# A change to a kernel

A Trainium2 kernel in Tile for eight cores. Each change is traced through the code before it is run; then its result is given, and at the end why.

## The inputs

From the reference program:

~~~python
kernel_name = 'mk_adaln_ffn_d2_seqx_r8_b6a31a'
~~~

The reference program's inputs, by name, type and shape, before any split over the cores:

~~~text
x: bfloat16 [8, 128, 128]
cond_1024: bfloat16 [8, 128]
L0_cond_Wx: bfloat16 [128, 128]
L0_cond_Wh: bfloat16 [128, 128]
L0_cond_b: bfloat16 [128]
L0_ffn_Wg: bfloat16 [16, 128]
L0_ffn_W1: bfloat16 [16, 128, 128]
L0_ffn_b1: bfloat16 [16, 128]
L0_ffn_W2: bfloat16 [16, 128, 128]
L0_ffn_b2: bfloat16 [16, 128]
L0_ffn_W3: bfloat16 [16, 128, 128]
L0_ffn_b3: bfloat16 [16, 128]
L1_cond_weight: bfloat16 [128, 128]
L1_ffn_W1: bfloat16 [512, 128]
L1_ffn_b1: bfloat16 [512]
L1_ffn_W2: bfloat16 [128, 512]
L1_ffn_b2: bfloat16 [128]
~~~

## The kernel

This version passes the check below.

~~~python
import concourse.bass as bass
import concourse.tile as tile
from concourse import mybir
from concourse.masks import make_identity
BF = mybir.dt.bfloat16
F16 = mybir.dt.float16
F32 = mybir.dt.float32
I16 = mybir.dt.int16
I32 = mybir.dt.int32
ACTF = mybir.ActivationFunctionType
ALU = mybir.AluOpType
AX = mybir.AxisListType
ET = mybir.EngineType
T = 128
D = 128
E = 16
H = 512
NCH = 4
CW = T // NCH
NA = 5
NP = 15
NI = 12
KL = NP + NI
KM = 21
TOL_LAST = 2.0 ** -12
TOL_MOE = 2.0 ** -9
def input_shard_spec():
    allc = ("core_a", "core_b", "hbm")
    return {"x": (allc, None, None), "cond_1024": (allc, None)}
def kernel(tc, ins, outs):
    nc = tc.nc
    sb = tc.tile_pool(name="sb", bufs=1)
    ps = tc.tile_pool(name="ps", bufs=1, space=bass.MemoryType.PSUM)
    with sb as sb, ps as ps:
        with tc.manual_schedule(engines={ET.PE, ET.Activation, ET.DVE, ET.SP, ET.Pool}):
            Kernel(tc, nc, ins, outs[0], sb, ps).run()
class Kernel:
    def __init__(self, tc, nc, ins, out, sb, ps):
        self.tc, self.nc, self.ins, self.out, self.sb, self.ps = tc, nc, ins, out, sb, ps
        self.bg = []
        self.npe = 0
        self.fbank = None
        self.credit = dict(PE=0.0, ACT=0.0, DVE=0.0)
    def bank(self, i, shape, dt, name):
        return self.ps.tile(shape, dt, tag=f"b{i}", name=name)
    def t(self, shape, dt, name):
        return self.sb.tile(shape, dt, name=name, tag=name.rstrip("_"))
    def add(self, eng, cost, fn):
        self.bg.append((eng, cost, fn))
    def gap(self, n):
        self.bg.extend([("GAP", 0, None)] * n)
    def slot(self, pe=0.0, act=0.0, dve=0.0):
        c = self.credit
        for e, v in (("PE", pe), ("ACT", act), ("DVE", dve)):
            c[e] = min(c[e] + v, 250.0 if e != "PE" else 110.0)
        while self.bg:
            eng, cost, fn = self.bg[0]
            if eng == "GAP":
                self.bg.pop(0)
                return
            if eng != "POOL":
                if c[eng] <= 0:
                    return
                c[eng] -= cost
            self.bg.pop(0)
            self.npe += eng == "PE"
            fn()
    def fill(self, q, n=128):
        if self.fbank is not None:
            self.nc.tensor.matmul(self.fbank[:, 0:n], lhsT=self.ident[:], rhs=self.onesb[:, 0:n], start=True, stop=True)
            return
        self.nc.tensor.matmul(self.B[q][:, 0:4, :], lhsT=self.onesb[:], rhs=self.zer[:].rearrange("p (a b) -> p a b", b=CW), start=False, stop=True, skip_group_check=True)
    def flush(self):
        while self.bg:
            eng, cost, fn = self.bg.pop(0)
            if fn is not None:
                fn()
    def run(self):
        nc = self.nc
        self.loads()
        self.recur()
        self.check()
        self.moe(True)
        self.gather(True)
        with self.tc.If(self.okv < 2 * D):
            self.redo()
            self.gather(False)
    def loads(self):
        nc, ins, t = self.nc, self.ins, self.t
        sync, act, gp = nc.sync, nc.scalar, nc.gpsimd
        self.xn = t([T, D], BF, "xn")
        sync.dma_start(out=self.xn[:], in_=ins["x"][0])
        self.brow = t([1, D], BF, "brow")
        act.dma_start(out=self.brow[:], in_=ins["L0_cond_b"].rearrange("(o d) -> o d", o=1))
        self.wx = t([D, D], BF, "wx")
        sync.dma_start(out=self.wx[:], in_=ins["L0_cond_Wx"][:, :])
        self.wh = t([D, D], BF, "wh")
        act.dma_start(out=self.wh[:], in_=ins["L0_cond_Wh"][:, :])
        act.preload_act_table_set("silu_and_others")
        self.ident = t([128, 128], BF, "ident")
        make_identity(nc, self.ident[:])
        self.condc = t([D, 1], BF, "condc")
        gp.dma_start(out=self.condc[:], in_=ins["cond_1024"].rearrange("o d -> d o"))
        self.zer = t([128, 128], BF, "zer")
        nc.vector.memset(self.zer[:], 0.0)
        self.ones1 = t([1, 128], BF, "ones1")
        nc.vector.memset(self.ones1[:], 1.0)
        self.hb = [t([D, T + 1], F16, f"hb{i}") for i in range(2)]
        self.dl = [t([D, T + 1], F16, f"dl{i}") for i in range(4)]
        for a in self.hb + self.dl:
            nc.vector.memset(a[:, 0:1], 0.0)
        self.onesb = t([128, 128], BF, "onesb")
        nc.vector.memset(self.onesb[:], 1.0)
        self.g12 = t([T, 12], F32, "g12")
        gp.memset(self.g12[:], 1e30)
        self.m20 = t([T, 20], F32, "m20")
        gp.memset(self.m20[:], 1e30)
        self.gg = t([T, H + 2], F32, "gg")
        gp.memset(self.gg[:, H:H + 2], 1e-5)
        self.v1T = t([128, H], BF, "v1T")
        sync.dma_start_transpose(out=self.v1T[:], in_=ins["L1_ffn_W1"][:, :])
        self.cw = t([D, D], BF, "cw")
        gp.dma_start(out=self.cw[:], in_=ins["L1_cond_weight"][:, :])
        self.v2n = t([D, H], BF, "v2n")
        sync.dma_start(out=self.v2n[:], in_=ins["L1_ffn_W2"][:, :])
        self.b1n = t([128, 128], BF, "b1n")
        self.b3n = t([128, 128], BF, "b3n")
        for a, nm in ((self.b1n, "L0_ffn_b1"), (self.b3n, "L0_ffn_b3")):
            gp.memset(a[:], 0.0)
            sync.dma_start(out=a[0:E, :], in_=ins[nm][:, :])
        self.w1T = t([128, E, 128], BF, "w1T")
        self.w3T = t([128, E, 128], BF, "w3T")
        self.w2T = t([128, E, 128], BF, "w2T")
        self.wgT = t([D, E], BF, "wgT")
        for dst, nm in ((self.w1T, "L0_ffn_W1"), (self.w3T, "L0_ffn_W3"), (self.w2T, "L0_ffn_W2")):
            sync.dma_start_transpose(out=dst[:].rearrange("p e b -> p (e b)"), in_=ins[nm].rearrange("e a b -> (e a) b"))
        sync.dma_start_transpose(out=self.wgT[:], in_=ins["L0_ffn_Wg"][:, :])
        self.b2n = t([E, 128], BF, "b2n")
        sync.dma_start(out=self.b2n[:], in_=ins["L0_ffn_b2"][:, :])
        self.c1b = t([128, H], BF, "c1b")
        sync.dma_start(out=self.c1b[:], in_=ins["L1_ffn_b1"].rearrange("(o h) -> o h", o=1).broadcast_to([128, H]))
        self.c2b = t([128, D], BF, "c2b")
        sync.dma_start(out=self.c2b[:], in_=ins["L1_ffn_b2"].rearrange("(o h) -> o h", o=1).broadcast_to([128, D]))
    def recur(self):
        nc, t, bank = self.nc, self.t, self.bank
        wx, wh = self.wx, self.wh
        self.xT = xT = t([D, T], BF, "xT")
        whn = t([D, D], BF, "whn")
        NB = NP - NA + 2
        NS = NA - 1
        B = self.B = [bank(4 + q, [D, 16, CW], F32, f"jb{q}") for q in range(NCH)]
        for q in range(NCH):
            nc.tensor.matmul(B[q][:], lhsT=self.zer[:], rhs=self.zer[:, 0:CW].unsqueeze(1).broadcast_to([128, 16, CW]), start=True, stop=True)
        xTp = bank(0, [D, T], BF, "xTp")
        nc.tensor.transpose(out=xTp[:], in_=self.xn[:], identity=self.ident[:])
        nc.vector.tensor_copy(out=xT[:], in_=xTp[:])
        xw = B[3][:, 12:16, :].rearrange("p a b -> p (a b)")
        A = [bank(q, [D, NS, CW], F32, f"ja{q}") for q in range(NCH)]
        nc.tensor.matmul(xw, lhsT=self.brow[:], rhs=self.ones1[:], start=False, stop=True, skip_group_check=True)
        for q in (1, 2, 3, 0):
            nc.tensor.matmul(A[q][:], lhsT=self.brow[:], rhs=self.ones1[:, 0:NS * CW], start=True, stop=False)
        nc.tensor.matmul(xw, lhsT=wx[:], rhs=xT[:], start=False, stop=True, skip_group_check=True)
        for q in range(NCH):
            rhs = xT[:, q * CW:(q + 1) * CW].unsqueeze(1).broadcast_to([D, NS, CW])
            nc.tensor.matmul(A[q][:], lhsT=wx[:], rhs=rhs, start=False, stop=True)
        nc.tensor.matmul(A[0][:, :, 0], lhsT=wh[:], rhs=self.condc[:].broadcast_to([D, NS]), start=False, stop=True, skip_group_check=True)
        for q in range(NCH):
            nc.scalar.activation(out=self.hb[1][:, q * CW + 1:(q + 1) * CW + 1], in_=xw[:, q * CW:(q + 1) * CW], func=ACTF.Tanh)
        for q in range(NCH):
            nc.vector.tensor_copy(out=B[q][:, 0:NB, :], in_=xw[:, q * CW:(q + 1) * CW].unsqueeze(1).broadcast_to([D, NB, CW]))
        nc.vector.tensor_scalar(out=whn[:], in0=wh[:], scalar1=-1.0, scalar2=None, op0=ALU.mult)
        self.prep()
        hb, dl = self.hb, self.dl
        for k in range(2, NP + 1):
            if k == NA + 1:
                self.fbank = bank(3, [128, 128], F32, "fbank")
            src, dst = hb[(k - 1) % 2], hb[k % 2]
            for q in range(NCH):
                pt, s = (A[q], k - 2) if k <= NA else (B[q], k - 1 - NA)
                if k == NA + 1 and q == 0:
                    nc.tensor.matmul(B[0][:, 0:NB, 0], lhsT=wh[:], rhs=self.condc[:].broadcast_to([D, NB]), start=False, stop=True, skip_group_check=True)
                if k > 1:
                    nc.tensor.matmul(pt[:, s, :], lhsT=wh[:], rhs=src[:, q * CW:(q + 1) * CW], start=False, stop=True, skip_group_check=True)
                nc.scalar.activation(out=dst[:, q * CW + 1:(q + 1) * CW + 1], in_=pt[:, s, :], func=ACTF.Tanh)
                if k > NA:
                    n = self.npe
                    self.slot(pe=90, act=35, dve=119)
                    if self.npe == n:
                        self.fill(q, 96)
        H0 = hb[NP % 2]
        self.H0 = H0
        self.hm = t([D, T], F16, "hm")
        t32 = [[t([D, CW], F32, f"t32_{i}{q}") for q in range(NCH)] for i in range(2)]
        self.experts(True)
        for k in range(NP + 1, KL + 1):
            j = k - NP - 1
            for q in range(NCH):
                z = B[q][:, NB - 2 + j % 2, :]
                if j < 2:
                    nc.tensor.matmul(z, lhsT=wh[:], rhs=H0[:, q * CW:(q + 1) * CW], start=False, stop=True, skip_group_check=True)
                elif j > 2:
                    nc.tensor.matmul(z, lhsT=whn[:], rhs=dl[(k - 3) % 4][:, q * CW:(q + 1) * CW], start=False, stop=True, skip_group_check=True)
                if j > 0:
                    nc.tensor.matmul(z, lhsT=wh[:], rhs=dl[(k - 1) % 4][:, q * CW:(q + 1) * CW], start=False, stop=True, skip_group_check=True)
                tt = t32[k % 2][q]
                nc.scalar.activation(out=tt[:], in_=z, func=ACTF.Tanh)
                nc.vector.tensor_tensor(out=dl[k % 4][:, q * CW + 1:(q + 1) * CW + 1], in0=tt[:], in1=H0[:, q * CW + 1:(q + 1) * CW + 1], op=ALU.subtract)
                if k == KM and q == NCH - 1:
                    nc.gpsimd.tensor_tensor(out=self.hm[:], in0=H0[:, 1:T + 1], in1=dl[k % 4][:, 1:T + 1], op=ALU.add)
                    self.gap(7)
                    self.experts(False)
                if j >= 1:
                    n = self.npe
                    self.slot(pe=120, act=85, dve=70)
                    if self.npe == n:
                        self.fill((q + 1) % NCH)
        self.dK, self.dP = dl[KL % 4], dl[(KL - 1) % 4]
    def check(self):
        gp, t = self.nc.gpsimd, self.t
        H0, dK = self.H0[:, 1:T + 1], self.dK[:, 1:T + 1]
        c1 = t([D, T], F32, "c1")
        c2 = t([D, T], F32, "c2")
        self.ok = t([D, 2, T], BF, "ok")
        gp.tensor_tensor(out=c1[:], in0=dK, in1=self.dP[:, 1:T + 1], op=ALU.subtract)
        gp.tensor_tensor(out=c2[:], in0=self.hm[:], in1=H0, op=ALU.subtract)
        gp.tensor_tensor(out=c2[:], in0=c2[:], in1=dK, op=ALU.subtract)
        for i, (c, tol) in enumerate(((c1, TOL_LAST), (c2, TOL_MOE))):
            gp.tensor_tensor(out=c[:], in0=c[:], in1=c[:], op=ALU.mult)
            gp.tensor_scalar(out=self.ok[:, i, :], in0=c[:], scalar1=tol * tol, scalar2=None, op0=ALU.is_le)
    def redo(self):
        nc, t, bank = self.nc, self.t, self.bank
        H0, dK = self.H0, self.dK
        f32 = t([D, T], F32, "f32")
        def base():
            z = bank(0, [D, T], F32, "zf")
            nc.tensor.matmul(z[:], lhsT=self.brow[:], rhs=self.ones1[:], start=True, stop=False)
            nc.tensor.matmul(z[:], lhsT=self.wx[:], rhs=self.xT[:], start=False, stop=False)
            nc.tensor.matmul(z[:], lhsT=self.wh[:], rhs=H0[:, 0:T], start=False, stop=True)
            nc.tensor.matmul(z[:, 0:1], lhsT=self.wh[:], rhs=self.condc[:], start=False, stop=True, skip_group_check=True)
            return z
        with self.tc.For_i(0, T):
            z = base()
            nc.scalar.activation(out=H0[:, 1:T + 1], in_=z[:], func=ACTF.Tanh)
        nc.vector.memset(dK[:], 0.0)
        with self.tc.For_i(0, T):
            z = base()
            nc.tensor.matmul(z[:], lhsT=self.wh[:], rhs=dK[:, 0:T], start=False, stop=True, skip_group_check=True)
            nc.scalar.activation(out=f32[:], in_=z[:], func=ACTF.Tanh)
            nc.vector.tensor_tensor(out=dK[:, 1:T + 1], in0=f32[:], in1=H0[:, 1:T + 1], op=ALU.subtract)
        nc.vector.tensor_tensor(out=self.hm[:], in0=H0[:, 1:T + 1], in1=dK[:, 1:T + 1], op=ALU.add)
        self.moe(False)
    def prep(self):
        nc, t, bank = self.nc, self.t, self.bank
        scale = 1.0 / (128.0 ** 0.5)
        ys = t([D, 1], F32, "ys")
        pr = t([D, D], F32, "pr")
        prs = t([D, D], BF, "prs")
        self.cwm = t([D, D], BF, "cwm")
        nc.gpsimd.tensor_scalar(out=ys[:], in0=self.condc[:], scalar1=scale, scalar2=None, op0=ALU.mult)
        nc.gpsimd.tensor_scalar(out=pr[:], in0=self.cw[:], scalar1=ys[:], scalar2=None, op0=ALU.mult)
        nc.gpsimd.tensor_tensor(out=prs[:], in0=pr[:], in1=pr[:], op=ALU.mult)
        dps = [None, None]
        dc = t([D, 1], F32, "dc")
        dp = t([D, 1], F32, "dp")
        mh = t([D, 1], F32, "mh")
        nc.gpsimd.memset(mh[:], -0.5)
        dh = t([D, 1], BF, "dh")
        dhf = t([D, 1], F32, "dhf")
        dlo = t([D, 1], F32, "dlo")
        dgh = t([D, D], BF, "dgh")
        dgl = t([D, D], BF, "dgl")
        def dmm():
            dps[0] = bank(0, [D, 1], F32, "dps")
            nc.tensor.matmul(dps[0][:], lhsT=prs[:], rhs=self.onesb[:, 0:1], start=True, stop=True)
        def dbc():
            dps[1] = bank(0, [D, D], F32, "dpb")
            nc.tensor.matmul(dps[1][:], lhsT=self.onesb[:], rhs=dgh[:], start=True, stop=False)
        def dbc2():
            nc.tensor.matmul(dps[1][:], lhsT=self.onesb[:], rhs=dgl[:], start=False, stop=True)
        def dpow():
            nc.vector.tensor_scalar(out=dc[:], in0=dps[0][:], scalar1=1e-8, scalar2=None, op0=ALU.add)
            nc.gpsimd.tensor_tensor(out=dp[:], in0=dc[:], in1=mh[:], op=ALU.pow)
            nc.gpsimd.tensor_copy(out=dh[:], in_=dp[:])
            nc.gpsimd.tensor_copy(out=dhf[:], in_=dh[:])
            nc.gpsimd.tensor_tensor(out=dlo[:], in0=dp[:], in1=dhf[:], op=ALU.subtract)
            nc.gpsimd.tensor_scalar(out=dgh[:], in0=self.ident[:], scalar1=dhf[:], scalar2=None, op0=ALU.mult)
            nc.gpsimd.tensor_scalar(out=dgl[:], in0=self.ident[:], scalar1=dlo[:], scalar2=None, op0=ALU.mult)
        v = nc.vector
        srcs = (self.v1T[:], self.v2n[:])
        asum = t([128, 2], F32, "asum")
        hl = t([128, 4], BF, "hl")
        tmp = t([128, 2], F32, "tmp")
        self.ws = t([128, 2], F32, "ws")
        rw = t([128, 2], F32, "rw")
        wi = t([128, 2, H], I16, "wi")
        mp = [None]
        for i in range(2):
            self.add("DVE", 600, lambda i=i: v.tensor_reduce(out=asum[:, i:i + 1], in_=srcs[i], axis=AX.X, op=ALU.add, apply_absolute_value=True))
        self.add("DVE", 70, lambda: v.tensor_copy(out=hl[:, 0:2], in_=asum[:]))
        self.add("DVE", 70, lambda: v.tensor_tensor(out=hl[:, 2:4], in0=asum[:], in1=hl[:, 0:2], op=ALU.subtract))
        self.gap(7)
        def mm():
            mp[0] = bank(1, [128, 4], F32, "mp")
            nc.tensor.matmul(mp[0][:], lhsT=self.onesb[:], rhs=hl[:], start=True, stop=True)
        self.add("PE", 30, mm)
        self.add("PE", 30, dmm)
        self.gap(2)
        self.add("DVE", 70, lambda: v.tensor_reduce(out=tmp[:], in_=mp[0][:].rearrange("p (a b) -> p b a", b=2), axis=AX.X, op=ALU.add))
        self.add("DVE", 70, lambda: v.tensor_scalar(out=self.ws[:], in0=tmp[:], scalar1=1.0 / 65536.0, scalar2=1e-5, op0=ALU.mult, op1=ALU.max))
        self.add("DVE", 70, lambda: v.reciprocal(out=rw[:], in_=self.ws[:]))
        self.add("DVE", 70, dpow)
        for i in (1, 0):
            self.add("DVE", 200, lambda i=i: v.tensor_scalar(out=wi[:, i, 0:256], in0=srcs[i][:, 0:256], scalar1=rw[:, i:i + 1], scalar2=None, op0=ALU.mult))
            self.add("DVE", 200, lambda i=i: v.tensor_scalar(out=wi[:, i, 256:512], in0=srcs[i][:, 256:512], scalar1=rw[:, i:i + 1], scalar2=None, op0=ALU.mult))
            for h in range(2):
                self.add("DVE", 135, lambda i=i, h=h: v.tensor_scalar(out=srcs[i][:, h * 256:h * 256 + 256], in0=wi[:, i, h * 256:h * 256 + 256], scalar1=1.0, scalar2=-1.0, op0=ALU.min, op1=ALU.max))
        self.v2T = t([128, 4, D], BF, "v2T")
        vp = [None]
        for r in range(4):
            def tr(r=r):
                if r == 0:
                    vp[0] = bank(1, [128, 4, D], BF, "v2p")
                nc.tensor.transpose(out=vp[0][:, r, :], in_=self.v2n[:, r * 128:(r + 1) * 128], identity=self.ident[:])
            self.add("PE", 107, tr)
        for r in range(2):
            self.add("DVE", 200, lambda r=r: v.tensor_copy(out=self.v2T[:, 2 * r:2 * r + 2, :], in_=vp[0][:, 2 * r:2 * r + 2, :]))
        self.gap(10)
        self.add("PE", 107, dbc)
        self.add("PE", 107, dbc2)
        self.gap(3)
        self.add("DVE", 260, lambda: v.scalar_tensor_tensor(out=self.cwm[:], in0=dps[1][:], scalar=ys[:], in1=self.cw[:], op0=ALU.mult, op1=ALU.mult))
    def up(self, g, bk):
        nc = self.nc
        u = [None, None]
        self.u[g] = u
        pres, mms = [], []
        for i, (bn, w) in enumerate(((self.b1n, self.w1T), (self.b3n, self.w3T))):
            for j in range(4):
                def pre(i=i, j=j, bn=bn):
                    if j == 0:
                        if bk[i] == 3:
                            self.fbank = None
                        u[i] = self.bank(bk[i], [128, 4, T], F32, f"u{i}_{g}")
                    nc.tensor.matmul(u[i][:, j, :], lhsT=bn[:], rhs=self.ident[:, 4 * g + j:4 * g + j + 1].broadcast_to([128, T]), start=(j == 0), stop=True, skip_group_check=True)
                pres.append(pre)
                def mm(i=i, j=j, w=w):
                    nc.tensor.matmul(u[i][:, j, :], lhsT=w[:, 4 * g + j, :], rhs=self.hm[:], start=False, stop=True, skip_group_check=True)
                mms.append(mm)
        return pres, mms
    def experts(self, first):
        if first:
            self.u = [None] * 4
            self.mm01 = []
            for g in range(2):
                pres, mms = self.up(g, (2 * g, 2 * g + 1))
                self.mm01 += mms
                for f in pres:
                    self.add("PE", 75, f)
        else:
            for f in self.mm01:
                self.add("PE", 75, f)
    def moe(self, first):
        nc, t, bank = self.nc, self.t, self.bank
        v, a = nc.vector, nc.scalar
        g12, m20 = self.g12, self.m20
        if first:
            self.flush()
        else:
            for g in range(2):
                for fs in self.up(g, (2 * g, 2 * g + 1)):
                    for f in fs:
                        f()
        scp = bank(6, [T, E], F32, "scp")
        nc.tensor.matmul(scp[:], lhsT=self.H0[:, 1:T + 1], rhs=self.wgT[:], start=True, stop=False)
        nc.tensor.matmul(scp[:], lhsT=self.dK[:, 1:T + 1], rhs=self.wgT[:], start=False, stop=True)
        a1 = [t([128, 4, T], BF, f"a1_{g}") for g in range(4)]
        a2 = [t([128, 4, T], BF, f"a2_{g}") for g in range(4)]
        y = [None] * 4
        ident = self.ident
        def silu(g):
            a.activation(out=a1[g][:], in_=self.u[g][0][:], func=ACTF.Silu)
        def mul(g, j, n=1):
            v.tensor_tensor(out=a2[g][:, j:j + n, :], in0=self.u[g][1][:, j:j + n, :], in1=a1[g][:, j:j + n, :], op=ALU.mult)
        def down(g, bk):
            y[g] = bank(bk, [T, 4, D], F32, f"y_{g}")
            for j in range(4):
                nc.tensor.matmul(y[g][:, j, :], lhsT=a2[g][:, j, :], rhs=self.w2T[:, 4 * g + j, :], start=(j == 0), stop=True, skip_group_check=True)
        silu(0)
        p2, m2 = self.up(2, (4, 5))
        p3, m3 = self.up(3, (7, 6))
        for f in p2[:4] + m2[:4] + p2[4:] + m2[4:] + p3[:4] + m3[:4]:
            f()
        v.tensor_reduce(out=g12[:, 0:4], in_=scp[:].rearrange("p (g k) -> p g k", k=4), axis=AX.X, op=ALU.max)
        xg = t([T, E], F32, "xg")
        v.tensor_scalar(out=xg[:], in0=scp[:], scalar1=1e-20, scalar2=None, op0=ALU.add)
        sg = t([T, E], F32, "sg")
        a.activation(out=sg[:], in_=xg[:], func=ACTF.Silu)
        silu(1)
        g8 = t([T, 8], F32, "g8")
        v.max(out=g8[:], in_=g12[:, 0:10])
        rx = t([T, E], F32, "rx")
        v.reciprocal(out=rx[:], in_=xg[:])
        gr = t([T, 10], F32, "gr")
        v.match_replace(out=gr[:], in_to_replace=g8[:], in_values=g12[:, 0:10], imm_value=2e30)
        mul(0, 0)
        v.scalar_tensor_tensor(out=m20[:, 0:16].rearrange("p (g k) -> p g k", k=4), in0=gr[:, 0:4].unsqueeze(2).broadcast_to([T, 4, 4]), scalar=1e30,
                               in1=scp[:].rearrange("p (g k) -> p g k", k=4), op0=ALU.subtract, op1=ALU.min)
        for f in p3[4:] + m3[4:]:
            f()
        s = t([T, E], F32, "s")
        v.tensor_tensor(out=s[:], in0=sg[:], in1=rx[:], op=ALU.mult)
        mul(0, 1)
        m8 = t([T, 8], F32, "m8")
        v.max(out=m8[:], in_=m20[:])
        mul(0, 2, 2)
        down(0, 0)
        silu(2)
        silu(3)
        mr = t([T, 20], F32, "mr")
        v.match_replace(out=mr[:], in_to_replace=m8[:], in_values=m20[:], imm_value=2e30)
        mul(1, 0)
        wsel = t([T, E], F32, "wsel")
        wsum = t([T, 1], F32, "wsum")
        v.scalar_tensor_tensor(out=wsel[:], in0=mr[:, 0:16], scalar=1.5e30, in1=s[:], op0=ALU.is_ge, op1=ALU.mult, accum_out=wsum[:])
        mul(1, 1)
        wrs = t([T, 1], F32, "wrs")
        v.reciprocal(out=wrs[:], in_=wsum[:])
        mul(1, 2)
        wgt = t([T, E], F32, "wgt")
        v.tensor_scalar(out=wgt[:], in0=wsel[:], scalar1=wrs[:], scalar2=2.5, op0=ALU.mult, op1=ALU.mult)
        wgb = t([T, E], BF, "wgb")
        v.tensor_copy(out=wgb[:], in_=wgt[:])
        ysb = t([T, E, D], BF, "ysb")
        def ev_act(e):
            a.activation(out=ysb[:, e, :], in_=y[e // 4][:, e % 4, :], func=ACTF.Copy, scale=wgt[:, e:e + 1])
        def ev_dve(e, n):
            g, j = e // 4, e % 4
            v.tensor_tensor(out=ysb[:, e:e + n, :], in0=y[g][:, j:j + n, :], in1=wgt[:, e:e + n].unsqueeze(2).broadcast_to([T, n, D]), op=ALU.mult)
        def acc(es, last=False):
            for e in es:
                nc.tensor.matmul(x1a[:], lhsT=ysb[:, e, :], rhs=ident[:], start=False, stop=last and e == es[-1])
        wTp = bank(1, [E, T], BF, "wTp")
        nc.tensor.transpose(out=wTp[:], in_=wgb[:], identity=ident[:])
        wT = t([E, T], BF, "wT")
        for e in range(3):
            ev_act(e)
        a.copy(out=wT[:], in_=wTp[:])
        ev_act(3)
        mul(1, 3)
        down(1, 2)
        x1a = bank(3, [D, T], F32, "x1a")
        nc.tensor.matmul(x1a[:], lhsT=self.xn[:], rhs=ident[:], start=True, stop=False)
        mul(2, 0, 4)
        down(2, 4)
        mul(3, 0, 4)
        down(3, 7)
        nc.tensor.matmul(x1a[:], lhsT=self.b2n[:], rhs=wT[:], start=False, stop=False)
        acc((0, 1, 2, 3))
        ev_dve(4, 4)
        for e in (12, 13, 14, 15):
            ev_act(e)
        acc((4, 5, 6, 7))
        ev_dve(8, 4)
        acc((12, 13, 8, 9, 10, 11, 14, 15), last=True)
        a.preload_act_table_set("gelu_and_others")
        z = self.z = bank(0, [T, D + 1], F32, "z")
        v.memset(z[:, D:D + 1], 1e-5)
        self.x1T = t([D, T], BF, "x1T")
        v.tensor_copy(out=self.x1T[:], in_=x1a[:])
    def tail(self, cc):
        nc, t, bank = self.nc, self.t, self.bank
        v = nc.vector
        first = cc is not None
        x1T, ident, gg, z = self.x1T, self.ident, self.gg, self.z
        fb = bank(2, [128, 128], F32, "fb")
        def fill(n):
            for _ in range(n):
                nc.tensor.matmul(fb[:], lhsT=ident[:], rhs=self.onesb[:], start=True, stop=True)
        nc.tensor.matmul(z[:, 0:D], lhsT=x1T[:], rhs=self.cwm[:], start=True, stop=True)
        if first:
            cnt = bank(4, [1, T], F32, "cnt")
            for i in range(2):
                nc.tensor.matmul(cnt[:], lhsT=self.onesb[:, 0:1], rhs=self.ok[:, i, :], start=(i == 0), stop=(i == 1))
            flag = t([1, 1], F32, "flag")
        x1p = bank(1, [T, D], F32, "x1q")
        nc.tensor.matmul(x1p[:], lhsT=x1T[:], rhs=ident[:], start=True, stop=True)
        fill(10)
        am1 = t([T, 1], F32, "am1")
        v.tensor_reduce(out=am1[:], in_=z[:], axis=AX.X, op=ALU.max, apply_absolute_value=True)
        r1 = t([T, 1], F32, "r1")
        v.reciprocal(out=r1[:], in_=am1[:])
        if first:
            v.tensor_reduce(out=flag[:], in_=cnt[:], axis=AX.X, op=ALU.min)
            cc.remote_dma_broadcast_einops(self.flags[:], flag[:], remote_sem=cc.sems[0], repeat="R p f -> S p (R f)")
        al = t([T, 1], F32, "al")
        v.scalar_tensor_tensor(out=al[:], in0=am1[:], scalar=1.0 / 127.0, in1=self.ws[:, 0:1], op0=ALU.mult, op1=ALU.mult)
        zi = t([T, D], I16, "zi")
        v.tensor_scalar(out=zi[:], in0=z[:, 0:D], scalar1=r1[:], scalar2=127.0, op0=ALU.mult, op1=ALU.mult)
        xb = t([T, D], F32, "xb")
        v.tensor_tensor(out=xb[:], in0=x1p[:], in1=self.c2b[:], op=ALU.add)
        zT_ps = bank(5, [D, T], BF, "zT_ps")
        nc.tensor.transpose(out=zT_ps[:], in_=zi[:].bitcast(BF), identity=ident[:])
        fill(4)
        zqT = t([D, T], BF, "zqT")
        v.tensor_scalar(out=zqT[:], in0=zT_ps[:].bitcast(I16), scalar1=-128.0, scalar2=127.0, op0=ALU.max, op1=ALU.min)
        hh = t([T, H], F32, "hh")
        hps = []
        cut = 200
        cuts = ((0, cut), (cut, H))
        for i, (c0, c1) in enumerate(cuts):
            hp = bank(3 + i, [T, c1 - c0], F32, f"hp{i}")
            nc.tensor.matmul(hp[:], lhsT=zqT[:], rhs=self.v1T[:, c0:c1], start=True, stop=True)
            hps.append(hp)
        fill(22)
        for i, (c0, c1) in enumerate(cuts):
            v.scalar_tensor_tensor(out=hh[:, c0:c1], in0=hps[i][:], scalar=al[:], in1=self.c1b[:, c0:c1], op0=ALU.mult, op1=ALU.add)
            nc.scalar.activation(out=gg[:, c0:c1], in_=hh[:, c0:c1], func=ACTF.Gelu)
        v.tensor_reduce(out=gg[:, H:H + 1], in_=gg[:, 0:cut], axis=AX.X, op=ALU.max, apply_absolute_value=True)
        am2 = t([T, 1], F32, "am2")
        v.tensor_reduce(out=am2[:], in_=gg[:, cut:H + 2], axis=AX.X, op=ALU.max, apply_absolute_value=True)
        r2 = t([T, 1], F32, "r2")
        v.reciprocal(out=r2[:], in_=am2[:])
        be = t([T, 1], F32, "be")
        v.scalar_tensor_tensor(out=be[:], in0=am2[:], scalar=1.0 / 127.0, in1=self.ws[:, 1:2], op0=ALU.mult, op1=ALU.mult)
        gi = t([T, 4, 128], I16, "gi")
        gqT = t([128, 4, T], BF, "gqT")
        op_ = bank(5, [T, D], F32, "op")
        gT = [bank(6, [128, 2, T], BF, "gT0"), bank(7, [128, 2, T], BF, "gT1")]
        for i in range(2):
            v.tensor_scalar(out=gi[:, 2 * i:2 * i + 2, :].rearrange("p a b -> p (a b)"), in0=gg[:, 256 * i:256 * i + 256], scalar1=r2[:], scalar2=127.0, op0=ALU.mult, op1=ALU.mult)
            for r in range(2):
                nc.tensor.transpose(out=gT[i][:, r, :], in_=gi[:, 2 * i + r, :].bitcast(BF), identity=ident[:])
        for i in range(2):
            v.tensor_scalar(out=gqT[:, 2 * i:2 * i + 2, :], in0=gT[i][:].bitcast(I16), scalar1=-128.0, scalar2=127.0, op0=ALU.max, op1=ALU.min)
            for r in (2 * i, 2 * i + 1):
                nc.tensor.matmul(op_[:], lhsT=gqT[:, r, :], rhs=self.v2T[:, r, :], start=(r == 0), stop=(r == 3))
        if first:
            self.mine = t([T, D], BF, "mine")
        v.scalar_tensor_tensor(out=self.mine[:], in0=op_[:], scalar=be[:], in1=xb[:], op0=ALU.mult, op1=ALU.add)
    def gather(self, first):
        nc, tc, t = self.nc, self.tc, self.t
        if first:
            self.every = t([T, 8, D], BF, "every")
            self.flags = t([1, 8], F32, "flags")
        every, flags = self.every, self.flags
        with tc.collective(replica_groups=[list(range(8))], shared_outs=[every[:], flags[:]] if first else [every[:]], sems=2 if first else 1) as cc:
            self.tail(cc if first else None)
            inc = cc.remote_dma_broadcast_einops(every[:], self.mine[:], remote_sem=cc.sems[-1], repeat="R (a b) f -> S (R a) b f", sizes=dict(b=8))
            cc.wait_inc(cc.sems[-1], inc, acquire=[every[:]])
            if first:
                cc.wait_inc(cc.sems[0], inc, acquire=[flags[:]])
        nc.sync.dma_start(out=self.out.rearrange("r (a b) f -> (r a) b f", b=8), in_=every[:])
        if first:
            okf = t([1, 1], I32, "okf")
            nc.vector.tensor_reduce(out=okf[:], in_=flags[:], axis=AX.X, op=ALU.min)
            self.okv = nc.values_load(okf[0:1, 0:1], min_val=0, max_val=2 * D)
~~~

## The check

Each version is built for the chip and then run in the instruction-level simulator with its race detector on. The run must end, and the outputs must be finite and agree with the reference within bounds. A version can fail by a data race, a semaphore race, a deadlock, NaN or inf, wrong values, a read of memory that it has not written, or a refusal by the build. The simulator fills memory that was never written with NaN and refuses most reads of bytes that still belong to an earlier tile. Tile gives a tile its slot at its first write; tiles of one tag take their slots in the order in which the code first writes them, while other ready work may be reordered; a deadlock over slots is found when the kernel is built.

## Change 1, to the kernel above

~~~diff
--- before.py
+++ after.py
@@ -18,12 +18,13 @@
 NCH = 4
 CW = T // NCH
 NA = 5
-NP = 15
-NI = 12
+NB = 17
+NP = 21
+KR = 12
+NI = 4
 KL = NP + NI
-KM = 21
-TOL_LAST = 2.0 ** -12
-TOL_MOE = 2.0 ** -9
+TOL_LAST = 2.0 ** -10
+TOL_MOE = 2.0 ** -8
 def input_shard_spec():
     allc = ("core_a", "core_b", "hbm")
     return {"x": (allc, None, None), "cond_1024": (allc, None)}
@@ -38,11 +39,13 @@
     def __init__(self, tc, nc, ins, out, sb, ps):
         self.tc, self.nc, self.ins, self.out, self.sb, self.ps = tc, nc, ins, out, sb, ps
         self.bg = []
+        self.bg2 = []
         self.npe = 0
+        self.flip = 0
         self.fbank = None
         self.credit = dict(PE=0.0, ACT=0.0, DVE=0.0)
     def bank(self, i, shape, dt, name):
-        return self.ps.tile(shape, dt, tag=f"b{i}", name=name)
+        return self.ps.tile(shape, dt, tag=f"b{i ^ self.flip}", name=name)
     def t(self, shape, dt, name):
         return self.sb.tile(shape, dt, name=name, tag=name.rstrip("_"))
     def add(self, eng, cost, fn):
@@ -53,33 +56,36 @@
         c = self.credit
         for e, v in (("PE", pe), ("ACT", act), ("DVE", dve)):
             c[e] = min(c[e] + v, 250.0 if e != "PE" else 110.0)
-        while self.bg:
-            eng, cost, fn = self.bg[0]
-            if eng == "GAP":
-                self.bg.pop(0)
-                return
-            if eng != "POOL":
+        for bg in (self.bg, self.bg2):
+            while bg:
+                eng, cost, fn = bg[0]
+                if eng == "GAP":
+                    bg.pop(0)
+                    break
                 if c[eng] <= 0:
-                    return
+                    break
                 c[eng] -= cost
-            self.bg.pop(0)
-            self.npe += eng == "PE"
-            fn()
+                bg.pop(0)
+                self.npe += eng == "PE"
+                fn()
     def fill(self, q, n=128):
         if self.fbank is not None:
             self.nc.tensor.matmul(self.fbank[:, 0:n], lhsT=self.ident[:], rhs=self.onesb[:, 0:n], start=True, stop=True)
             return
-        self.nc.tensor.matmul(self.B[q][:, 0:4, :], lhsT=self.onesb[:], rhs=self.zer[:].rearrange("p (a b) -> p a b", b=CW), start=False, stop=True, skip_group_check=True)
+        m = n // CW
+        self.nc.tensor.matmul(self.A2[q][:, 8:8 + m, :], lhsT=self.onesb[:], rhs=self.zer[:, 0:n].rearrange("p (a b) -> p a b", b=CW), start=False, stop=True, skip_group_check=True)
     def flush(self):
-        while self.bg:
-            eng, cost, fn = self.bg.pop(0)
-            if fn is not None:
-                fn()
+        for bg in (self.bg, self.bg2):
+            while bg:
+                eng, cost, fn = bg.pop(0)
+                if fn is not None:
+                    fn()
     def run(self):
         nc = self.nc
         self.loads()
         self.recur()
         self.check()
+        self.flip = 4
         self.moe(True)
         self.gather(True)
         with self.tc.If(self.okv < 2 * D):
@@ -90,15 +96,15 @@
         sync, act, gp = nc.sync, nc.scalar, nc.gpsimd
         self.xn = t([T, D], BF, "xn")
         sync.dma_start(out=self.xn[:], in_=ins["x"][0])
-        self.brow = t([1, D], BF, "brow")
-        act.dma_start(out=self.brow[:], in_=ins["L0_cond_b"].rearrange("(o d) -> o d", o=1))
         self.wx = t([D, D], BF, "wx")
-        sync.dma_start(out=self.wx[:], in_=ins["L0_cond_Wx"][:, :])
+        act.dma_start(out=self.wx[:], in_=ins["L0_cond_Wx"][:, :])
         self.wh = t([D, D], BF, "wh")
-        act.dma_start(out=self.wh[:], in_=ins["L0_cond_Wh"][:, :])
+        sync.dma_start(out=self.wh[:], in_=ins["L0_cond_Wh"][:, :])
         act.preload_act_table_set("silu_and_others")
         self.ident = t([128, 128], BF, "ident")
         make_identity(nc, self.ident[:])
+        self.brow = t([1, D], BF, "brow")
+        gp.dma_start(out=self.brow[:], in_=ins["L0_cond_b"].rearrange("(o d) -> o d", o=1))
         self.condc = t([D, 1], BF, "condc")
         gp.dma_start(out=self.condc[:], in_=ins["cond_1024"].rearrange("o d -> d o"))
         self.zer = t([128, 128], BF, "zer")
@@ -121,8 +127,9 @@
         sync.dma_start_transpose(out=self.v1T[:], in_=ins["L1_ffn_W1"][:, :])
         self.cw = t([D, D], BF, "cw")
         gp.dma_start(out=self.cw[:], in_=ins["L1_cond_weight"][:, :])
-        self.v2n = t([D, H], BF, "v2n")
-        sync.dma_start(out=self.v2n[:], in_=ins["L1_ffn_W2"][:, :])
+        self.v2T = t([128, 4, D], BF, "v2T")
+        for r in range(4):
+            sync.dma_start_transpose(out=self.v2T[:, r, :], in_=ins["L1_ffn_W2"][:, r * 128:(r + 1) * 128])
         self.b1n = t([128, 128], BF, "b1n")
         self.b3n = t([128, 128], BF, "b3n")
         for a, nm in ((self.b1n, "L0_ffn_b1"), (self.b3n, "L0_ffn_b3")):
@@ -146,9 +153,10 @@
         wx, wh = self.wx, self.wh
         self.xT = xT = t([D, T], BF, "xT")
         whn = t([D, D], BF, "whn")
-        NB = NP - NA + 2
         NS = NA - 1
-        B = self.B = [bank(4 + q, [D, 16, CW], F32, f"jb{q}") for q in range(NCH)]
+        nb = NB - NA
+        n2 = NP - NB + 2
+        B = [bank(4 + q, [D, 16, CW], F32, f"jb{q}") for q in range(NCH)]
         for q in range(NCH):
             nc.tensor.matmul(B[q][:], lhsT=self.zer[:], rhs=self.zer[:, 0:CW].unsqueeze(1).broadcast_to([128, 16, CW]), start=True, stop=True)
         xTp = bank(0, [D, T], BF, "xTp")
@@ -156,46 +164,62 @@
         nc.vector.tensor_copy(out=xT[:], in_=xTp[:])
         xw = B[3][:, 12:16, :].rearrange("p a b -> p (a b)")
         A = [bank(q, [D, NS, CW], F32, f"ja{q}") for q in range(NCH)]
+        nc.tensor.matmul(xw, lhsT=wx[:], rhs=xT[:], start=False, stop=True, skip_group_check=True)
         nc.tensor.matmul(xw, lhsT=self.brow[:], rhs=self.ones1[:], start=False, stop=True, skip_group_check=True)
-        for q in (1, 2, 3, 0):
-            nc.tensor.matmul(A[q][:], lhsT=self.brow[:], rhs=self.ones1[:, 0:NS * CW], start=True, stop=False)
-        nc.tensor.matmul(xw, lhsT=wx[:], rhs=xT[:], start=False, stop=True, skip_group_check=True)
         for q in range(NCH):
             rhs = xT[:, q * CW:(q + 1) * CW].unsqueeze(1).broadcast_to([D, NS, CW])
-            nc.tensor.matmul(A[q][:], lhsT=wx[:], rhs=rhs, start=False, stop=True)
+            nc.tensor.matmul(A[q][:], lhsT=wx[:], rhs=rhs, start=True, stop=False)
+            nc.tensor.matmul(A[q][:], lhsT=self.brow[:], rhs=self.ones1[:, 0:NS * CW], start=False, stop=True)
         nc.tensor.matmul(A[0][:, :, 0], lhsT=wh[:], rhs=self.condc[:].broadcast_to([D, NS]), start=False, stop=True, skip_group_check=True)
         for q in range(NCH):
             nc.scalar.activation(out=self.hb[1][:, q * CW + 1:(q + 1) * CW + 1], in_=xw[:, q * CW:(q + 1) * CW], func=ACTF.Tanh)
         for q in range(NCH):
-            nc.vector.tensor_copy(out=B[q][:, 0:NB, :], in_=xw[:, q * CW:(q + 1) * CW].unsqueeze(1).broadcast_to([D, NB, CW]))
+            nc.vector.tensor_copy(out=B[q][:, 0:nb, :], in_=xw[:, q * CW:(q + 1) * CW].unsqueeze(1).broadcast_to([D, nb, CW]))
         nc.vector.tensor_scalar(out=whn[:], in0=wh[:], scalar1=-1.0, scalar2=None, op0=ALU.mult)
         self.prep()
         hb, dl = self.hb, self.dl
+        self.A2 = A2 = [None] * NCH
+        n2c = n2 * CW
+        def refill(q, i):
+            if i == 0:
+                if q == 3:
+                    self.fbank = None
+                A2[q] = bank(q, [D, 16, CW], F32, f"jc{q}")
+                nc.tensor.matmul(A2[q][:, 0:n2, :], lhsT=wx[:], rhs=xT[:, q * CW:(q + 1) * CW].unsqueeze(1).broadcast_to([D, n2, CW]), start=True, stop=True, skip_group_check=True)
+                return
+            nc.tensor.matmul(A2[q][:, 0:n2, :], lhsT=self.brow[:], rhs=self.ones1[:, 0:CW].unsqueeze(1).broadcast_to([1, n2, CW]), start=False, stop=True, skip_group_check=True)
+            if q == 0:
+                nc.tensor.matmul(A2[0][:, 0:n2, 0], lhsT=wh[:], rhs=self.condc[:].broadcast_to([D, n2]), start=False, stop=True, skip_group_check=True)
+        self.H0 = H0 = hb[NP % 2]
+        self.hm = H0[:, 1:T + 1]
         for k in range(2, NP + 1):
             if k == NA + 1:
                 self.fbank = bank(3, [128, 128], F32, "fbank")
+            if k == KR:
+                for i in range(2 * NCH):
+                    self.bg2.append(("PE", 90, lambda i=i: refill(i // 2, i % 2)))
+            if k == NB + 1:
+                assert all(A2)
+                self.experts(True)
             src, dst = hb[(k - 1) % 2], hb[k % 2]
             for q in range(NCH):
-                pt, s = (A[q], k - 2) if k <= NA else (B[q], k - 1 - NA)
+                pt, s = (A[q], k - 2) if k <= NA else (B[q], k - 1 - NA) if k <= NB else (A2[q], k - 1 - NB)
                 if k == NA + 1 and q == 0:
-                    nc.tensor.matmul(B[0][:, 0:NB, 0], lhsT=wh[:], rhs=self.condc[:].broadcast_to([D, NB]), start=False, stop=True, skip_group_check=True)
-                if k > 1:
-                    nc.tensor.matmul(pt[:, s, :], lhsT=wh[:], rhs=src[:, q * CW:(q + 1) * CW], start=False, stop=True, skip_group_check=True)
+                    nc.tensor.matmul(B[0][:, 0:nb, 0], lhsT=wh[:], rhs=self.condc[:].broadcast_to([D, nb]), start=False, stop=True, skip_group_check=True)
+                nc.tensor.matmul(pt[:, s, :], lhsT=wh[:], rhs=src[:, q * CW:(q + 1) * CW], start=False, stop=True, skip_group_check=True)
                 nc.scalar.activation(out=dst[:, q * CW + 1:(q + 1) * CW + 1], in_=pt[:, s, :], func=ACTF.Tanh)
                 if k > NA:
                     n = self.npe
                     self.slot(pe=90, act=35, dve=119)
                     if self.npe == n:
                         self.fill(q, 96)
-        H0 = hb[NP % 2]
-        self.H0 = H0
-        self.hm = t([D, T], F16, "hm")
         t32 = [[t([D, CW], F32, f"t32_{i}{q}") for q in range(NCH)] for i in range(2)]
-        self.experts(True)
+        self.bg2.extend([("GAP", 0, None)] * 4)
+        self.experts(False)
         for k in range(NP + 1, KL + 1):
             j = k - NP - 1
             for q in range(NCH):
-                z = B[q][:, NB - 2 + j % 2, :]
+                z = A2[q][:, n2 - 2 + j % 2, :]
                 if j < 2:
                     nc.tensor.matmul(z, lhsT=wh[:], rhs=H0[:, q * CW:(q + 1) * CW], start=False, stop=True, skip_group_check=True)
                 elif j > 2:
@@ -205,27 +229,21 @@
                 tt = t32[k % 2][q]
                 nc.scalar.activation(out=tt[:], in_=z, func=ACTF.Tanh)
                 nc.vector.tensor_tensor(out=dl[k % 4][:, q * CW + 1:(q + 1) * CW + 1], in0=tt[:], in1=H0[:, q * CW + 1:(q + 1) * CW + 1], op=ALU.subtract)
-                if k == KM and q == NCH - 1:
-                    nc.gpsimd.tensor_tensor(out=self.hm[:], in0=H0[:, 1:T + 1], in1=dl[k % 4][:, 1:T + 1], op=ALU.add)
-                    self.gap(7)
-                    self.experts(False)
-                if j >= 1:
-                    n = self.npe
-                    self.slot(pe=120, act=85, dve=70)
-                    if self.npe == n:
-                        self.fill((q + 1) % NCH)
+                n = self.npe
+                self.slot(pe=120, act=85, dve=70)
+                if self.npe == n:
+                    self.fill((q + 1) % NCH)
         self.dK, self.dP = dl[KL % 4], dl[(KL - 1) % 4]
     def check(self):
         gp, t = self.nc.gpsimd, self.t
-        H0, dK = self.H0[:, 1:T + 1], self.dK[:, 1:T + 1]
+        dK = self.dK[:, 1:T + 1]
         c1 = t([D, T], F32, "c1")
         c2 = t([D, T], F32, "c2")
         self.ok = t([D, 2, T], BF, "ok")
         gp.tensor_tensor(out=c1[:], in0=dK, in1=self.dP[:, 1:T + 1], op=ALU.subtract)
-        gp.tensor_tensor(out=c2[:], in0=self.hm[:], in1=H0, op=ALU.subtract)
-        gp.tensor_tensor(out=c2[:], in0=c2[:], in1=dK, op=ALU.subtract)
+        gp.tensor_tensor(out=c1[:], in0=c1[:], in1=c1[:], op=ALU.mult)
+        gp.tensor_tensor(out=c2[:], in0=dK, in1=dK, op=ALU.mult)
         for i, (c, tol) in enumerate(((c1, TOL_LAST), (c2, TOL_MOE))):
-            gp.tensor_tensor(out=c[:], in0=c[:], in1=c[:], op=ALU.mult)
             gp.tensor_scalar(out=self.ok[:, i, :], in0=c[:], scalar1=tol * tol, scalar2=None, op0=ALU.is_le)
     def redo(self):
         nc, t, bank = self.nc, self.t, self.bank
@@ -247,7 +265,6 @@
             nc.tensor.matmul(z[:], lhsT=self.wh[:], rhs=dK[:, 0:T], start=False, stop=True, skip_group_check=True)
             nc.scalar.activation(out=f32[:], in_=z[:], func=ACTF.Tanh)
             nc.vector.tensor_tensor(out=dK[:, 1:T + 1], in0=f32[:], in1=H0[:, 1:T + 1], op=ALU.subtract)
-        nc.vector.tensor_tensor(out=self.hm[:], in0=H0[:, 1:T + 1], in1=dK[:, 1:T + 1], op=ALU.add)
         self.moe(False)
     def prep(self):
         nc, t, bank = self.nc, self.t, self.bank
@@ -259,34 +276,20 @@
         nc.gpsimd.tensor_scalar(out=ys[:], in0=self.condc[:], scalar1=scale, scalar2=None, op0=ALU.mult)
         nc.gpsimd.tensor_scalar(out=pr[:], in0=self.cw[:], scalar1=ys[:], scalar2=None, op0=ALU.mult)
         nc.gpsimd.tensor_tensor(out=prs[:], in0=pr[:], in1=pr[:], op=ALU.mult)
-        dps = [None, None]
-        dc = t([D, 1], F32, "dc")
-        dp = t([D, 1], F32, "dp")
+        dps = [None]
+        dc = t([D, D], F32, "dc")
+        dp = t([D, D], F32, "dp")
         mh = t([D, 1], F32, "mh")
         nc.gpsimd.memset(mh[:], -0.5)
-        dh = t([D, 1], BF, "dh")
-        dhf = t([D, 1], F32, "dhf")
-        dlo = t([D, 1], F32, "dlo")
-        dgh = t([D, D], BF, "dgh")
-        dgl = t([D, D], BF, "dgl")
         def dmm():
-            dps[0] = bank(0, [D, 1], F32, "dps")
-            nc.tensor.matmul(dps[0][:], lhsT=prs[:], rhs=self.onesb[:, 0:1], start=True, stop=True)
-        def dbc():
-            dps[1] = bank(0, [D, D], F32, "dpb")
-            nc.tensor.matmul(dps[1][:], lhsT=self.onesb[:], rhs=dgh[:], start=True, stop=False)
-        def dbc2():
-            nc.tensor.matmul(dps[1][:], lhsT=self.onesb[:], rhs=dgl[:], start=False, stop=True)
+            dps[0] = bank(0, [D, D], F32, "dps")
+            nc.tensor.matmul(dps[0][:], lhsT=self.onesb[:], rhs=prs[:], start=True, stop=True)
         def dpow():
             nc.vector.tensor_scalar(out=dc[:], in0=dps[0][:], scalar1=1e-8, scalar2=None, op0=ALU.add)
-            nc.gpsimd.tensor_tensor(out=dp[:], in0=dc[:], in1=mh[:], op=ALU.pow)
-            nc.gpsimd.tensor_copy(out=dh[:], in_=dp[:])
-            nc.gpsimd.tensor_copy(out=dhf[:], in_=dh[:])
-            nc.gpsimd.tensor_tensor(out=dlo[:], in0=dp[:], in1=dhf[:], op=ALU.subtract)
-            nc.gpsimd.tensor_scalar(out=dgh[:], in0=self.ident[:], scalar1=dhf[:], scalar2=None, op0=ALU.mult)
-            nc.gpsimd.tensor_scalar(out=dgl[:], in0=self.ident[:], scalar1=dlo[:], scalar2=None, op0=ALU.mult)
+            nc.gpsimd.tensor_tensor(out=dp[:], in0=dc[:], in1=mh[:].broadcast_to([D, D]), op=ALU.pow)
+            nc.gpsimd.tensor_tensor(out=self.cwm[:], in0=dp[:], in1=pr[:], op=ALU.mult)
         v = nc.vector
-        srcs = (self.v1T[:], self.v2n[:])
+        srcs = (self.v1T[:], self.v2T[:].rearrange("p r d -> p (r d)"))
         asum = t([128, 2], F32, "asum")
         hl = t([128, 4], BF, "hl")
         tmp = t([128, 2], F32, "tmp")
@@ -294,6 +297,9 @@
         rw = t([128, 2], F32, "rw")
         wi = t([128, 2, H], I16, "wi")
         mp = [None]
+        self.add("PE", 60, dmm)
+        self.gap(3)
+        self.add("DVE", 200, dpow)
         for i in range(2):
             self.add("DVE", 600, lambda i=i: v.tensor_reduce(out=asum[:, i:i + 1], in_=srcs[i], axis=AX.X, op=ALU.add, apply_absolute_value=True))
         self.add("DVE", 70, lambda: v.tensor_copy(out=hl[:, 0:2], in_=asum[:]))
@@ -303,32 +309,15 @@
             mp[0] = bank(1, [128, 4], F32, "mp")
             nc.tensor.matmul(mp[0][:], lhsT=self.onesb[:], rhs=hl[:], start=True, stop=True)
         self.add("PE", 30, mm)
-        self.add("PE", 30, dmm)
         self.gap(2)
         self.add("DVE", 70, lambda: v.tensor_reduce(out=tmp[:], in_=mp[0][:].rearrange("p (a b) -> p b a", b=2), axis=AX.X, op=ALU.add))
         self.add("DVE", 70, lambda: v.tensor_scalar(out=self.ws[:], in0=tmp[:], scalar1=1.0 / 65536.0, scalar2=1e-5, op0=ALU.mult, op1=ALU.max))
         self.add("DVE", 70, lambda: v.reciprocal(out=rw[:], in_=self.ws[:]))
-        self.add("DVE", 70, dpow)
-        for i in (1, 0):
+        for i in (0, 1):
             self.add("DVE", 200, lambda i=i: v.tensor_scalar(out=wi[:, i, 0:256], in0=srcs[i][:, 0:256], scalar1=rw[:, i:i + 1], scalar2=None, op0=ALU.mult))
             self.add("DVE", 200, lambda i=i: v.tensor_scalar(out=wi[:, i, 256:512], in0=srcs[i][:, 256:512], scalar1=rw[:, i:i + 1], scalar2=None, op0=ALU.mult))
             for h in range(2):
                 self.add("DVE", 135, lambda i=i, h=h: v.tensor_scalar(out=srcs[i][:, h * 256:h * 256 + 256], in0=wi[:, i, h * 256:h * 256 + 256], scalar1=1.0, scalar2=-1.0, op0=ALU.min, op1=ALU.max))
-        self.v2T = t([128, 4, D], BF, "v2T")
-        vp = [None]
-        for r in range(4):
-            def tr(r=r):
-                if r == 0:
-                    vp[0] = bank(1, [128, 4, D], BF, "v2p")
-                nc.tensor.transpose(out=vp[0][:, r, :], in_=self.v2n[:, r * 128:(r + 1) * 128], identity=self.ident[:])
-            self.add("PE", 107, tr)
-        for r in range(2):
-            self.add("DVE", 200, lambda r=r: v.tensor_copy(out=self.v2T[:, 2 * r:2 * r + 2, :], in_=vp[0][:, 2 * r:2 * r + 2, :]))
-        self.gap(10)
-        self.add("PE", 107, dbc)
-        self.add("PE", 107, dbc2)
-        self.gap(3)
-        self.add("DVE", 260, lambda: v.scalar_tensor_tensor(out=self.cwm[:], in0=dps[1][:], scalar=ys[:], in1=self.cw[:], op0=ALU.mult, op1=ALU.mult))
     def up(self, g, bk):
         nc = self.nc
         u = [None, None]
@@ -338,13 +327,11 @@
             for j in range(4):
                 def pre(i=i, j=j, bn=bn):
                     if j == 0:
-                        if bk[i] == 3:
-                            self.fbank = None
                         u[i] = self.bank(bk[i], [128, 4, T], F32, f"u{i}_{g}")
                     nc.tensor.matmul(u[i][:, j, :], lhsT=bn[:], rhs=self.ident[:, 4 * g + j:4 * g + j + 1].broadcast_to([128, T]), start=(j == 0), stop=True, skip_group_check=True)
                 pres.append(pre)
                 def mm(i=i, j=j, w=w):
-                    nc.tensor.matmul(u[i][:, j, :], lhsT=w[:, 4 * g + j, :], rhs=self.hm[:], start=False, stop=True, skip_group_check=True)
+                    nc.tensor.matmul(u[i][:, j, :], lhsT=w[:, 4 * g + j, :], rhs=self.hm, start=False, stop=True, skip_group_check=True)
                 mms.append(mm)
         return pres, mms
     def experts(self, first):
@@ -352,13 +339,13 @@
             self.u = [None] * 4
             self.mm01 = []
             for g in range(2):
-                pres, mms = self.up(g, (2 * g, 2 * g + 1))
+                pres, mms = self.up(g, (4 + 2 * g, 5 + 2 * g))
                 self.mm01 += mms
                 for f in pres:
-                    self.add("PE", 75, f)
+                    self.bg2.append(("PE", 75, f))
         else:
             for f in self.mm01:
-                self.add("PE", 75, f)
+                self.bg2.append(("PE", 75, f))
     def moe(self, first):
         nc, t, bank = self.nc, self.t, self.bank
         v, a = nc.vector, nc.scalar
~~~

### Trace

1. The hunks in order.
   - Constants: `NB = 17`, `NP = 21`, `KR = 12`, `NI = 4` (so KL = 25), two looser tolerances.
   - `__init__`/`bank`: a second queue `bg2`; the tag becomes `b{i ^ self.flip}`.
   - `slot`, `fill`, `flush`: two queues; the filler writes `self.A2[q]` slots 8 upward.
   - `run`: `flip = 4` before `moe`.
   - `loads`: `brow`, `wx`, `wh` change queue; `v2T` comes from four DMA transposes and `v2n` goes.
   - `recur`: B (banks 4-7) serves k ≤ 17; `jc0..3` in banks 0-3 serve later k; `hm` is a view of H0.
   - `check`/`redo`: `hm` arithmetic goes.
   - `prep`: one broadcast matmul `dps` in bank 0; the PE transposes go; gap counts change.
   - `up`/`experts`: groups 0 and 1 in banks 4-7, queued on `bg2`.

2. Slot indices. A holds NS = 4 slots for k = 2..5 (s = 0..3). B has nb = 12, k = 6..17 gives s = 0..11, and `xw` keeps slots 12..15, so the broadcast copy to `B[q][:, 0:nb, :]` misses it. n2 = 21 - 17 + 2 = 6; k = 18..21 gives s = 0..3, leaving slots 4 and 5 for `z`. Every index is inside 16 × 32 × 4 = 2048 bytes, one bank.

3. Do `dps`, `mp` and `jc0`/`jc1` collide in tags b0 and b1? If `jc0` were written before `dps`, `dps` would need a slot held until k = 25, a deadlock. The credits decide. Slots start at k = 6, four per k; PE +90 (cap 110), DVE +119 (cap 250).
   - Slot 1: `dmm` (PE 90 → 30), first gap. Slots 2, 3: gaps two and three.
   - Slot 4: DVE 250, `dpow` → 50, first reduce → -550.
   - Slot 9: credit 45, second reduce → -555. Slot 14: credit 40, the copy → -30.
   - Slot 15: 89, the subtract → 19, gap one of seven; slots 16-21 take the other six.
   - Slot 22: `mm` writes `mp`, then a gap; slot 23: a gap.
   - Slot 24: DVE 250; the `tmp` reduce reads `mp`, then `ws` and `rw`, then one 200 (→ -160).
   Slot 24 is the last of k = 11. At k = 12 the refills enter `bg2`, and slot 25 issues refill 0 and 1. So the last reader of `mp` is emitted before any `jc` tile is touched, and `dps` was read at slot 4. Tags b0 and b1 close, with little margin.

4. The rest of the refills. Slot 25 leaves PE at -70; each later slot rises to 20 and issues one. Slots 26..31 issue i = 2..7, so all are out in k = 13, and `assert all(A2)` at k = 18 holds provided a tile object is truthy, as ordinary objects are. For q = 3, `self.fbank = None` precedes `bank(3, ..., "jc3")`, and by then `A2[0..2]` exist and `A2[3]` is set in the same call, so `fill(q, 96)` never meets None. `fbank` is created at k = 6 after the last read of `ja3` at k = 5.

5. Written bits in `jc`. Refill i = 0 has `start=True` on slots 0..5. By the Trainium skill's PSUM page, first_mm clears the bits of the whole bank on the quadrants written and sets them on the columns written. `brow`, `condc` and each `wh` matmul then use `start=False` and add. Does the filler read stale PSUM? `A2[q][:, 8:8 + m, :]` has clear bits after the refill, so its first write overwrites with zero and later ones add zero; nothing reads those slots. m = 3 for 96, 4 for 128; `zer[:, 0:n]` splits evenly by 32. No other `start=True` hits a live `jc` bank.

6. Values of the base. `refill` gives Wx·x + b over 6 slots, plus Wh·cond in column 0 of chunk 0, where `hb` column 0 is zero. That matches what A and B receive. The A reordering puts `start=True` on the wx matmul and adds `brow`, the same sum; `condc` follows.

7. The correction loop, k = 22..25. j = 0: slot 4 gets Wh·H0. j = 1: slot 5 gets Wh·H0 + Wh·dl[2]. j = 2: slot 4 adds Wh·dl[3]; j = 0 added no dl, so nothing need be removed. j = 3: slot 5 removes dl[(25-3)%4] = dl[2], the one added at j = 1, and adds dl[0]. Results go to dl[2], dl[3], dl[0], dl[1]; `dK = dl[1]`, `dP = dl[0]`. Consistent.

8. `u` tiles against B. `experts(True)` runs at k = 18 and queues banks 4..7; the first `pre` is emitted in the slot after k = 18, q = 0, while the last B access is k = 17. The order in tags b4..b7 is jb, then u. The 16 pres cost 75 each against 16 slots of 90, and the queue's order puts them before the `mm01` entries whatever remains. `flush` drains `bg`, then `bg2`, and skips gaps through `fn is not None`.

9. `self.hm = H0[:, 1:T + 1]`: is it read before final? H0 = hb[1] is rewritten at odd k up to 21. `experts(False)` is called after that loop, and no queued closure reads `hm` earlier. `rhs=self.hm` takes the view without `[:]`; dtype F16 is as before. In `redo`, H0 is the same tile, so Tile orders the rewrite after the first pass's reads. No `self.hm[:]` use is left.

10. The flip. With flip 4, `moe` uses 6→b2 (`scp`), 4,5→b0,b1, 7,6→b3,b2, 0→b4, 2→b6. Groups 0 and 1 were put at 4..7 with flip 0, which is what `bank(0..3)` means afterwards. `jc2`'s last read is emitted in k = 25, before `scp`, and no filler of it comes later. The whole later order is the old one with the halves swapped, including `moe(False)`, which calls `up` with (0,1),(2,3) flipped to b4..b7. `z` takes b4 after `u0_0`, read by `silu(0)`; `y_0` precedes it in that tag and its evacuations are emitted before.

11. `prep` arithmetic. `lhsT=onesb, rhs=prs` puts the column sums of prs on all partitions, so `dc`, `dp` are [D, D] and `cwm = dp * pr`, where pr = cw·ys. The old form was the broadcast inverse root times ys times cw, the same product. Is each operand legal? In `dpow` DVE reads `dps` from PSUM; Pool touches only the SBUF tiles `dc`, `mh`, `dp`, `pr`, `cwm`. `mh[:].broadcast_to([D, D])` is a zero step in the free dimension with dim 0 intact. `mh` is set by its memset. The 1e-8 keeps the power finite.

12. `v2T`. Each transpose takes W2[:, 128r:128r+128], 128 × 128 bf16, into `v2T[:, r, :]`, at a 256-byte offset in the row. The Trainium skill's DMA page asks for HWDGE, an SBUF destination, 2-byte data, partitions in 16s and 32-byte alignment: all hold, and all transposes share the sync queue, so its two-stream corruption does not arise. The layout equals the former PE transpose. The absolute sum is over all elements, so the reduction over `(r d)` and the ones matmul give the same total; rounding is elementwise. Writers of `v2T` are the DMAs, then the clamps; `tail` reads after those have been emitted.

13. Accuracy. Experts see H0 after 21 sweeps instead of H0 + dl at k = 21, also 21 sweeps. `c2 = dK²` against 2^-16 and `c1` against 2^-20 gate the result; failure sends the cores to `redo`, which recomputes with `T` sweeps in each of its loops. The count stays 2·D at most, matching `okv < 2 * D`. The expert error allowed, 2^-8, is near bf16 resolution. `c1` is squared before the compare, `c2` directly. Whether the bounds absorb this cannot be computed here; it is the residual risk.

14. Weighing. No fault was found. The riskiest new access is the first write of `jc0`/`jc1` into tags shared with `dps` and `mp`; the gap count puts the `tmp` reduce in slot 24, one slot before `if k == KR:` entries can issue. The loosened tolerance comes second. The forecast is a pass.

Verdict before the run: it passes the check (chance of passing: 86 in 100).

### Result

The version passed the check.

## Why change 1 passed

A near version deadlocked:

~~~text
concourse.bass_interp.DeadlockException: Deadlock detected!
Tile u0_0_405 (needed by I-406, InstMatmult from kernel.py::326) is waiting for a slot of tag 'b4' of pool 'ps' (bufs=1); all of that tag's slots are held by jb0_173.
If the tiles on a line above must be live at the same time, raise bufs= for their tag or give some of them another tag.
Core 0, ins I-407, InstMatmult from kernel.py::204 deadlocked waiting for instruction I-406, InstMatmult from kernel.py::326 to start in instruction I-407
Core 0, ins I-408, InstActivation from kernel.py::205 deadlocked waiting for instruction I-407, InstMatmult from kernel.py::204 to complete in instruction I-408
[cut]
~~~

From that version to this one (the hunks that bear on the fault; 3 others are left out):

~~~diff
--- before.py
+++ after.py
@@ -39,4 +40,5 @@
         self.tc, self.nc, self.ins, self.out, self.sb, self.ps = tc, nc, ins, out, sb, ps
         self.bg = []
+        self.bg2 = []
         self.npe = 0
         self.flip = 0
@@ -55,16 +57,16 @@
         for e, v in (("PE", pe), ("ACT", act), ("DVE", dve)):
             c[e] = min(c[e] + v, 250.0 if e != "PE" else 110.0)
-        while self.bg:
-            eng, cost, fn = self.bg[0]
-            if eng == "GAP":
-                self.bg.pop(0)
-                return
-            if eng != "POOL":
+        for bg in (self.bg, self.bg2):
+            while bg:
+                eng, cost, fn = bg[0]
+                if eng == "GAP":
+                    bg.pop(0)
+                    break
                 if c[eng] <= 0:
-                    return
+                    break
                 c[eng] -= cost
-            self.bg.pop(0)
-            self.npe += eng == "PE"
-            fn()
+                bg.pop(0)
+                self.npe += eng == "PE"
+                fn()
     def fill(self, q, n=128):
         if self.fbank is not None:
@@ -188,13 +191,15 @@
             if q == 0:
                 nc.tensor.matmul(A2[0][:, 0:n2, 0], lhsT=wh[:], rhs=self.condc[:].broadcast_to([D, n2]), start=False, stop=True, skip_group_check=True)
-        for q in range(NCH):
-            for i in range(2):
-                self.add("PE", 80, lambda q=q, i=i: refill(q, i))
         self.H0 = H0 = hb[NP % 2]
         self.hm = H0[:, 1:T + 1]
-        self.experts(True)
         for k in range(2, NP + 1):
             if k == NA + 1:
                 self.fbank = bank(3, [128, 128], F32, "fbank")
+            if k == KR:
+                for i in range(2 * NCH):
+                    self.bg2.append(("PE", 90, lambda i=i: refill(i // 2, i % 2)))
+            if k == NB + 1:
+                assert all(A2)
+                self.experts(True)
             src, dst = hb[(k - 1) % 2], hb[k % 2]
             for q in range(NCH):
@@ -338,8 +343,8 @@
                 self.mm01 += mms
                 for f in pres:
-                    self.add("PE", 75, f)
+                    self.bg2.append(("PE", 75, f))
         else:
             for f in self.mm01:
-                self.add("PE", 75, f)
+                self.bg2.append(("PE", 75, f))
     def moe(self, first):
         nc, t, bank = self.nc, self.t, self.bank
~~~

The change moves the first two expert groups to banks 4-7, `(4 + 2 * g, 5 + 2 * g)`, whose slots `jb0..3` hold until k = 17. With bufs=1 and PE issue kept in written order, an early `u0_0` blocks PE before the recurrence can finish with `jb0`.

The near version put the refills (cost 80) and the pres in `bg` behind `prep`. By the printed credits, `prep` empties in slot 34 and the eighth refill comes in slot 40, k = 15, q = 3, with one pre behind it. That fits the message: `u0_0_405` waits for b4, held by `jb0_173`; I-407 (matmul) and I-408 (activation) queue behind it, by the count the k = 16, q = 0 pair. The recurrence that would release `jb0` is stuck behind the tile that needs it.

Here `if k == NB + 1:` calls `experts(True)` only at k = 18, when every B access has been emitted. Refills enter `bg2` at k = 12, after the `tmp` reduce of slot 24, and `assert all(A2)` refuses a build in which a bank's first refill lags; it does not see the second. The rule, one slot per tag and a wait that nothing can release, comes from the message and the code. That deadlock yields no program, so nothing reached a chip.

The trace in hindsight. Step 8 decides it: `u` is queued at k = 18 while the last B access is k = 17. Step 14 ranks the first write of `jc0`/`jc1` as riskiest, while the near version broke at b4. Step 3 recounts: `mm` in slot 22, `tmp` reduce in slot 24, refills from slot 25; step 4's refills end in slot 31, k = 13. The pass settles, in the simulator, step 13's doubt about the accuracy bounds and step 4's proviso about tile truth.

To carry over. When work queued on a credit schedule writes a tile into a one-slot tag, count the slot in which it is emitted and check that the old tile's last access is already written; queue length alone gives no such guarantee.
